# A change to a kernel

A Trainium2 kernel in raw Bass. Each change is traced through the code before it is run; then its result is given, and at the end why.

## The inputs

From the reference program:

~~~python
kernel_name = 'mk_flamingo_gated_d4_seqx_r8_7597c8'
~~~

The reference program's inputs, by name, type and shape:

~~~text
x: float32 [8, 256, 128]
ctx_2048: float32 [8, 64, 256]
mask_BxS2_if0: int32 [8, 64]
mask_BxS2_ik0: int32 [8, 64]
g_xattn: float32 [4]
g_ffn: float32 [4]
L0_xattn_W_in: float32 [128, 128]
L0_xattn_b_in: float32 [128]
L0_xattn_g_res: float32 [128]
L0_xattn_g_init: float32 [256]
L0_ffn_gate_w: float32 [128, 8]
L0_ffn_gate_b: float32 [8]
L0_ffn_w1: float32 [8, 128, 256]
L0_ffn_b1: float32 [8, 256]
L0_ffn_w2: float32 [8, 128, 256]
L0_ffn_b2: float32 [8, 256]
L0_ffn_wg: float32 [8, 256, 256]
L0_ffn_bg: float32 [8, 256]
L0_ffn_w3: float32 [8, 256, 128]
L0_ffn_b3: float32 [8, 128]
L1_xattn_w_qkv: float32 [384, 128]
L1_xattn_w_proj: float32 [128, 128]
L1_xattn_b_proj: float32 [128]
L1_ffn_in_proj_w: float32 [384, 128]
L1_ffn_in_proj_b: float32 [384]
L1_ffn_out_w: float32 [128, 128]
L1_ffn_out_b: float32 [128]
L1_ffn_ln1_g: float32 [128]
L1_ffn_ln1_b: float32 [128]
L1_ffn_router_w: float32 [8, 128]
L1_ffn_router_b: float32 [8]
L1_ffn_w1: float32 [8, 128, 128]
L1_ffn_b1: float32 [8, 128]
L1_ffn_w2: float32 [8, 128, 128]
L1_ffn_b2: float32 [8, 128]
L1_ffn_ln2_g: float32 [128]
L1_ffn_ln2_b: float32 [128]
L2_xattn_b: float32 [1]
L2_ffn_w_router: float32 [8, 128]
L2_ffn_w_gate: float32 [256, 128]
L2_ffn_w_down: float32 [8, 128, 256]
L3_xattn_Wq: float32 [128, 1024]
L3_xattn_Wkv: float32 [256, 2048]
L3_xattn_null_kv: float32 [2, 64]
L3_xattn_Wout: float32 [1024, 128]
L3_xattn_ln_scale: float32 [128]
L3_xattn_ln_bias: float32 [128]
L3_ffn_Wr: float32 [128, 8]
L3_ffn_W1: float32 [8, 128, 512]
L3_ffn_W2: float32 [8, 512, 128]
~~~

## The kernel

This version passes the check below. Parts that the changes do not touch are left out, as marked.

~~~python
import math
from contextlib import ExitStack
import concourse.bass as bass
from concourse import mybir
F32 = mybir.dt.float32
I32 = mybir.dt.int32
BF16 = mybir.dt.bfloat16
ALU = mybir.AluOpType
ACT = mybir.ActivationFunctionType
AX = mybir.AxisListType
P = 128
B, S, D = 8, 256, 128
NT = B * S // P
SC, DC = 64, 256
E = 8
GROUP = 4
NG = NT // GROUP
CHUNK = GROUP * P
EPS = 1e-5
# ... lines 20 to 24 left out
class Arena:
    def __init__(self, tensor, size):
        self.tensor, self.size, self.at = tensor, size, 0
    def take(self, n):
        a = self.at
        self.at += n
        assert self.at <= self.size, (self.at, self.size)
        return self.tensor[:, a:a + n]
class Core:
    def __init__(self, nc, ctx, d):
        self.nc, self.ctx, self.d = nc, ctx, d
        self.psum = ctx.enter_context(nc.psum_tensor("psum", [P, 8, 512], F32))
        self.bank = [self.psum[:, i, :] for i in range(8)]
        self.X = self.sb("X", [P, NT, D])
        self.XN = self.sb("XN", [P, NT, D])
        self.XT = self.sb("XT", [P, NT * P])
        self.stats = self.sb("stats", [P, NT, 6])
        self.moments = self.sb("moments", [P, NT, 2])
        self.veps = self.sb("veps", [P, NT])
        self.rstd = self.sb("rstd", [P, NT])
        self.gates = self.sb("gates", [P, 8])
        self.scratch_tensor = self.sb("scratch", [P, 12544])
# ... lines 47 to 53 stand in the diff
        self.turned_done = self.sem("turned_done")
        self.routers, self.spreads = 0, 0
        self.logits_done, self.shift_done = self.sem("logits_done"), self.sem("shift_done")
        self.exp_done = self.sem("exp_done")
        self.rows_turned, self.rows_copied = self.sem("rows_turned"), self.sem("rows_copied")
        self.bias_products = self.sem("bias_products")
        self.gathered, self.gathered_before = [self.sem("gathered%d" % u) for u in range(NG)], [0] * NG
        self.rank_uses, self.ranks_counted = 0, self.sem("ranks_counted")
        self.dve_chain, self.pool_chain = Chain(self, "dve_chain"), Chain(self, "pool_chain")
# ... lines 63 to 66 left out
    def sb(self, name, shape, dt=F32):
        return self.ctx.enter_context(self.nc.sbuf_tensor(name, shape, dt))
    def sem(self, name):
        return self.ctx.enter_context(self.nc.semaphore(name))
class Chain:
    def __init__(self, c, name):
        self.sem, self.n = c.sem(name), 0
    def link(self, eng, ins):
        eng.wait_ge(self.sem, self.step(ins))
    def step(self, ins):
        self.n += 1
# ... lines 78 to 89 stand in the diff
        self.at += 1
        for j in range(GROUP * g, GROUP * g + GROUP):
            if ready is not None:
                v.wait_ge(ready, j + 1)
            v.bn_stats(c.stats[:, j, :], self.src[:, j, :]).then_inc(c.stats_done, 1)
        for j in range(GROUP * g, GROUP * g + GROUP):
            v.wait_ge(c.stats_done, self.tiles_before + j + 1)
# ... lines 97 to 129 stand in the diff
    def pool_group(self, g_, g):
        c = self.c
        a, b = GROUP * g, GROUP * g + GROUP
        g_.wait_ge(c.moments_done, self.tiles_before + b)
        g_.tensor_scalar(c.veps[:, a:b], c.moments[:, a:b, 1], self.mul, self.add,
                         ALU.mult, ALU.add).then_inc(c.veps_done, 1)
        g_.wait_ge(c.veps_done, self.groups_before + g + 1)
        g_.tensor_tensor(c.rstd[:, a:b], c.veps[:, a:b], c.minus_half[:, a:b],
                         ALU.pow).then_inc(c.rstd_done, 1)
    def pe(self, t):
        self.turn.pe(t)
    def act(self, a):
        self.turn.act(a)
class Turn:
    def __init__(self, c, src, dst, ready, per_group, base=0, banks=(6, 7)):
        self.c, self.src, self.dst, self.ready, self.per_group = c, src, dst, ready, per_group
        self.base, self.banks, self.before = base, banks, NG * c.turns
        c.turns += 1
    def wait(self, eng, groups):
        eng.wait_ge(self.c.turned_done, self.before + groups)
    def pe(self, t):
        for g in range(NG):
            self.pe_group(t, g)
    def pe_group(self, t, g):
        c = self.c
        t.wait_ge(self.ready, self.base + self.per_group * (g + 1))
        if g >= 2:
            self.wait(t, g - 1)
        for i in range(GROUP):
            last = t.transpose(c.bank[self.banks[g % 2]][:, i * P:(i + 1) * P],
                               self.src[:, GROUP * g + i, :], c.ident[:])
        last.then_inc(c.transposed, 1)
    def act(self, a):
        for g in range(NG):
            self.act_group(a, g)
    def act_group(self, a, g):
        c = self.c
        a.wait_ge(c.transposed, self.before + g + 1)
        a.activation(self.dst[:, g * CHUNK:(g + 1) * CHUNK], c.bank[self.banks[g % 2]][:, :],
                     ACT.Copy).then_inc(c.turned_done, 1)
class Steps:
    def __init__(self, c, name, steps):
        self.sem, self.at = c.sem(name), {n: i + 1 for i, n in enumerate(steps.split())}
    def wait(self, eng, step):
        eng.wait_ge(self.sem, self.at[step])
class Load:
    def __init__(self, c, name):
        self.sem, self.parts, self.issued = c.sem(name + "_loaded"), [], False
# ... lines 178 to 180 left out
    def issue(self, eng):
# ... lines 182 to 184 left out
        for dst, src in self.parts:
            eng.dma_start(dst, src).then_inc(self.sem, 16)
    def wait(self, eng):
        eng.wait_ge(self.sem, 16 * len(self.parts))
class Constants:
    def __init__(self, c):
        self.c = c
        c.ident = c.sb("ident", [P, P])
        c.ident16 = c.sb("ident16", [P, P], BF16)
        c.ones = c.sb("ones", [P, P])
        c.half_ones16 = c.sb("half_ones16", [P, P], BF16)
        c.half_upto = c.sb("half_upto", [P, P])
        c.before = c.sb("before", [P, P])
        c.minus_half = c.sb("minus_half", [P, NT])
        c.expert_m8 = c.sb("expert_m8", [P, E])
        c.column = c.sb("column", [P, S])
        c.row64 = c.sb("row64", [P, 2])
        c.head16 = c.sb("head16", [P, 8])
        c.parity = c.sb("parity", [P, 8])
        c.tile8 = c.sb("tile8", [P, NT])
        c.spread8 = c.sb("spread8", [E, P])
        c.decay = c.sb("decay", [P, P])
        c.decayT = c.sb("decayT", [P, P])
        self.own = c.pool_chain
        c.constants_done = c.sem("constants_done")
    def pool(self, g):
        c, own = self.c, self.own
        def select(t, pattern, base, mult, op=ALU.is_ge, fill=0.0):
# ... lines 213 to 248 left out
class DepoolStage:
    def __init__(self, c):
        self.c = c
        sc, d = c.scratch(), c.d
        self.norm = Norm(c, c.X, c.XN, 1.0 + EPS, EPS * EPS, c.XT)
# ... lines 254 to 267 left out
        self.all_added = NG
# ... lines 269 to 274 left out
        self.own = c.dve_chain
# ... lines 276 to 280 left out
    def dve(self, v):
        c, s, own, sm, norm = self.c, self.s, self.own, self.small, self.norm
        norm.stats(v, 0)
        norm.stats(v, 1)
# ... lines 285 to 293 left out
        norm.normalize(v, 0)
        norm.stats(v, 2)
# ... lines 296 to 302 left out
        norm.normalize(v, 1)
# ... lines 304 to 307 left out
        norm.stats(v, 3)
# ... lines 309 to 315 left out
        norm.normalize(v, 2)
# ... lines 317 to 320 left out
        norm.normalize(v, 3)
        for q in range(NG):
            tiles = slice(GROUP * q, GROUP * q + GROUP)
            v.wait_ge(s["product"], q + 1)
            rows = c.X[:, tiles, :].rearrange("p j d -> p (j d)")
            v.scalar_tensor_tensor(rows, c.bank[q][:, :], c.gates[:, 0:1], rows, ALU.mult, ALU.add) \
# ... lines 327 to 333 stand in the diff
        self.norm.pool_group(g, 1)
        self.from_act.wait(g, "square3")
        g.tensor_scalar(sm[:, 5, :], sm[:, 4, :], 1.0 / DC, EPS, ALU.mult, ALU.add) \
            .then_inc(self.from_pool.sem, 1)
        self.from_pool.wait(g, "patch_eps")
        g.tensor_tensor(sm[:, 6, :], sm[:, 5, :], c.minus_half[:, 0:4], ALU.pow) \
            .then_inc(self.from_pool.sem, 1)
        self.norm.pool_group(g, 2)
        self.norm.pool_group(g, 3)
    def act(self, a):
# ... lines 344 to 352 left out
        self.norm.turn.act_group(a, 0)
        self.norm.turn.act_group(a, 1)
# ... lines 355 to 357 left out
        self.norm.turn.act_group(a, 2)
        self.norm.turn.act_group(a, 3)
    def pe(self, t):
        c, s, turn = self.c, self.s, self.norm.turn
# ... lines 362 to 365 left out
        turn.pe_group(t, 0)
        turn.pe_group(t, 1)
# ... lines 368 to 382 left out
        def embed(q):
            turn.wait(t, q + 1)
# ... lines 385 to 400 left out
class Routing:
    def __init__(self, c):
        self.c = c
        self.small = c.sb("routing_small", [P, 16, NT])
        self.wide = c.sb("routing_wide", [P, 8, NT, E])
# ... lines 406 to 419 left out
class Router:
    def __init__(self, c):
        c.routers += 1
        self.c, self.n = c, c.routers
    def pe(self, t, turn, weights):
# ... lines 425 to 429 left out
        self.pe_group(t, NG - 1, turn, weights).then_inc(c.logits_done, 1)
    def pe_group(self, t, g, turn, weights):
        c = self.c
        turn.wait(t, g + 1)
# ... lines 434 to 440 left out
    def softmax(self, v, logits, prob, top):
        c, own, shape = self.c, self.c.dve_chain, (P, NT, E)
        own.link(v, v.tensor_reduce(top, logits, AX.X, ALU.max))
        v.tensor_tensor(prob, logits, bc(top[:, :, None], shape), ALU.subtract).then_inc(c.shift_done, 1)
# ... lines 445 to 451 left out
class ExpertBias:
    def __init__(self, c, table, bias, arena):
        self.c, self.table, self.bias = c, table, bias
        self.turned = arena.take(P)
        self.rows = arena.take(NT * D).rearrange("p (j d) -> p j d", j=NT)
        self.before, self.products_before = 2 * c.spreads, NG * c.spreads
        c.spreads += 1
# ... lines 459 to 461 left out
    def spread_act(self, a):
        c = self.c
        a.wait_ge(c.rows_turned, self.before + 1)
# ... lines 465 to 467 left out
    def pe(self, t):
# ... lines 469 to 471 left out
        t.wait_ge(c.rows_copied, self.before + 2)
# ... lines 473 to 475 left out
    def act(self, a):
        c = self.c
        a.wait_ge(c.rows_turned, self.before + 2)
        a.activation(self.turned, c.bank[4][:, 0:P], ACT.Copy).then_inc(c.rows_copied, 1)
    def dve(self, v, rows, done):
        c = self.c
        for q in range(NG):
            v.wait_ge(c.bias_products, self.products_before + q + 1)
            j = GROUP * q
            v.tensor_tensor(rows[:, j:j + GROUP, :], rows[:, j:j + GROUP, :],
                            c.bank[q][:, :].rearrange("p (j d) -> p j d", d=D), ALU.add).then_inc(done, 1)
class SortedPairStage:
# ... lines 488 to 495 left out
    def __init__(self, c):
        self.c = c
        sc, d = c.scratch(), c.d
        self.norm = Norm(c, c.X, c.XN, 1.0, EPS, c.XT)
# ... lines 500 to 503 left out
        self.all_added = NG + NT
# ... lines 505 to 518 left out
        early.at = R * 1280
# ... lines 520 to 551 left out
        self.own, self.own_pool = c.dve_chain, c.pool_chain
# ... lines 553 to 575 left out
    def dve(self, v):
        c, s, own, r = self.c, self.s, self.own, self.c.routing
# ... lines 578 to 588 left out
        v.tensor_tensor(gap, m2, m1, ALU.subtract).then_inc(c.shift_done, 1)
# ... lines 590 to 593 left out
        count, tiles, even, odd, single, none = (self.counts[:, k, :] for k in range(6))
# ... lines 595 to 630 left out
        for q in range(4):
            at = slice(8 * q, 8 * q + 8)
            v.tensor_tensor(self.place_hot[:, at, :], bc(self.place16[:, None, :], (P, 8, P)),
                            bc(low[:, at][:, :, None], (P, 8, P)), ALU.is_equal).then_inc(self.routed.sem, 1)
# ... lines 635 to 639 left out
        code, pad, back, at = (self.codes[:, k, :] for k in range(4))
# ... lines 641 to 646 left out
        v.tensor_copy(self.gather_at[:], at).then_inc(self.routed.sem, 1)
# ... lines 648 to 677 left out
        def multiply(n):
# ... lines 679 to 681 left out
            rows, at = self.width(n) * P, 2 * self.place(n)
            for k in range(2):
                v.wait_ge(s["second_copied"], 2 * n + k + 1)
                v.scalar_tensor_tensor(self.z[:, n % 2, k, 0:rows], c.bank[n % 2][:, k * self.SLOTS:k * self.SLOTS + rows],
                                       self.block_bias[:, 0, at + k:at + k + 1], self.x2[:, n % 2, k, 0:rows],
# ... lines 687 to 699 left out
        self.bias_sum.dve(v, c.X, s["added"])
        for g in range(NG):
            v.wait_ge(self.loaded[g], 64 * self.uses(g) + 32)
            v.wait_ge(s["added"], NG + GROUP * g)
            for j in range(GROUP * g, GROUP * g + GROUP):
                own.step(v.scalar_tensor_tensor(c.X[:, j, :], self.results[:, 0, j, :], w1[:, j:j + 1], c.X[:, j, :],
                                                ALU.mult, ALU.add))
            for i in range(GROUP):
                j = GROUP * g + i
                v.wait_ge(own.sem, own.n - GROUP + i + 1)
                v.scalar_tensor_tensor(c.X[:, j, :], self.results[:, 1, j, :], w2[:, j:j + 1], c.X[:, j, :],
# ... lines 711 to 717 stand in the diff
                           pattern=[[NT, 2], [1, NT], [0, self.TILES]], base=1, channel_multiplier=0,
                           allow_small_or_imprecise_dtypes=True))
        own.link(g, g.iota(self.row[:], pattern=[[0, 1]], base=0, channel_multiplier=1,
# ... lines 721 to 729 left out
                           channel_multiplier=0, allow_small_or_imprecise_dtypes=True))
        own.link(g, g.iota(self.experts[:], pattern=[[1, E]], base=0, channel_multiplier=0,
                           allow_small_or_imprecise_dtypes=True))
# ... lines 733 to 739 stand in the diff
            if n >= self.RING:
                g.wait_ge(s["turned"], n - self.RING + 1)
            for i in range(self.width(n)):
                at = self.tile(n) + i
                g.indirect_dma_start(self.rows[:, u, i, :], None, self.given,
                                     bass.IndirectOffsetOnAxis(ap=self.gather_at[:, at:at + 1], axis=0),
                                     bounds_check=NT * P - 1, oob_is_err=False).then_inc(self.gathered[u], 16)
        def scatter(n):
            u = n % self.RING
            g.wait_ge(s["out"], n + 1)
            for i in range(self.width(n)):
                at = self.tile(n) + i
                g.indirect_dma_start(self.made, bass.IndirectOffsetOnAxis(ap=self.scatter_at[:, at:at + 1], axis=0),
# ... lines 753 to 763 left out
    def sync(self, sp):
        c, s, d = self.c, self.s, self.c.d
        for q in range(NG):
            self.norm.wait_normed(sp, GROUP * q + GROUP)
            sp.dma_start(self.given.rearrange("(j p) d -> p j d", p=P)[:, GROUP * q:GROUP * q + GROUP, :],
                         c.XN[:, GROUP * q:GROUP * q + GROUP, :]).then_inc(s["stored"], 16)
# ... lines 770 to 789 left out
    def act(self, a):
# ... lines 791 to 798 left out
        def take_rows(n):
            a.wait_ge(s["turned"], n + 1)
# ... lines 801 to 804 left out
        def copy_second(n):
# ... lines 806 to 808 left out
            rows, at = self.width(n) * P, 2 * self.place(n)
# ... lines 810 to 813 left out
        def silu(n):
# ... lines 815 to 817 left out
            rows, at = self.width(n) * P, 2 * self.place(n)
            for k in range(2):
                a.activation(self.act_out[:, n % 2, k, 0:rows], c.bank[4 + n % 2][:, k * self.SLOTS:k * self.SLOTS + rows],
                             ACT.Silu, bias=self.block_bias[:, 2, at + k:at + k + 1]).then_inc(s["silu"], 1)
# ... lines 822 to 832 left out
    def pe(self, t):
# ... lines 834 to 848 left out
        def turn(n):
# ... lines 850 to 855 left out
            last.then_inc(s["turned"], 1)
# ... lines 857 to 904 left out
class HeadsStage:
    H, DH = 16, 8
    SCALE = 8 ** -0.5
    KEYS = S + SC
    VW = 168
    def __init__(self, c):
        self.c, self.all_added = c, NT
        sc, d = c.scratch(), c.d
        self.norm = Norm(c, c.X, c.XN, 1.0, EPS, c.XT)
# ... lines 914 to 951 left out
        c, s, own = self.c, self.s, self.c.pool_chain
# ... lines 953 to 962 left out
    def pool(self, g):
        c, s, own = self.c, self.s, self.c.pool_chain
        self.norm.pool(g)
        c.c2_load.wait(g)
        for b in range(B):
            if b:
                g.wait_ge(s["k_t"], 2 * b)
            own.link(g, g.tensor_copy(self.rest_c, c.C2[0:64, b, 0:D].rearrange("p (h c) -> p h c", c=8)))
            self.split_keys(g, own, self.rest_c, self.KC)
            g.wait_ge(s["split"], 6 * b + 6)
            self.split_keys(g, own, self.rest[:, 1], self.K)
            g.memset(self.K[:, :, 6, 0:3], 1.0).then_inc(s["k_rows"], 1)
            g.wait_ge(s["k_rows"], b + 1)
            if b == 0:
                self.load.wait(g)
                own.link(g, g.tensor_scalar(self.b_proj[:], self.b_proj[:], c.gates[:, 1:2], None, ALU.mult))
                self.norm.wait_normed(g, NT)
                own.link(g, g.tensor_tensor(c.X[:, :, :], c.X[:, :, :], bc(self.b_proj[:, None, :], (P, NT, D)),
                                            ALU.add))
            if b >= 2:
                g.wait_ge(s["av"], 4 * (b - 1))
            for half in range(2):
                rows = c.C2[64 * half:64 * half + 64, b, D:2 * D].rearrange("p (k a c) -> p k a c", a=2, c=8)
                g.tensor_copy(self.vc_rows(half, b % 2)[:, :, 0:8], rows[:, :, half, :]).then_inc(s["values"], 1)
                g.wait_ge(s["values"], 2 * b + half + 1)
    def pe(self, t):
# ... lines 989 to 993 left out
        def project(b, i):
            self.norm.turn.wait(t, b // 2 + 1)
            if b >= 2:
                t.wait_ge(s["added"], 2 * (b - 1))
            elif b == 1:
                self.norm.turn.wait(t, NG)
# ... lines 1000 to 1002 left out
        def turn(rows, i, k, out):
# ... lines 1004 to 1066 left out
        def key_major(b, h):
# ... lines 1068 to 1076 left out
            last.then_inc(s["st"], 1)
        def values(b, j):
            if j == 0:
                if b:
                    t.wait_ge(s["added"], 2 * b)
# ... lines 1082 to 1153 left out
    def act(self, a):
# ... lines 1155 to 1167 left out
        def mask(b):
            a.wait_ge(s["k_t"], 2 * b + 1)
            for q in range(2):
                a.activation(self.KM[:, q:16:2, S:S + SC],
                             bank[2].bitcast(BF16)[:, 0:512].rearrange("p (k t) -> p k t", t=SC), ACT.Copy,
                             scale=c.parity[:, q:q + 1]).then_inc(s["masked"], 1)
            a.wait_ge(s["k_t"], 2 * b + 2)
            for q in range(2):
                a.activation(self.KM[:, 8 + q:16:2, 0:S],
                             bank[1].bitcast(BF16)[:, :].rearrange("p (k t) -> p k t", t=S), ACT.Copy,
                             scale=c.parity[:, q:q + 1]).then_inc(s["masked"], 1)
# ... lines 1179 to 1192 left out
        def exp_own(b, h):
            n = 16 * b + h
            a.wait_ge(s["st"], n + 1)
# ... lines 1196 to 1212 left out
    def dve(self, v):
        c, s = self.c, self.s
        self.norm.dve(v)
        bank, own = c.bank, c.dve_chain
# ... lines 1217 to 1229 left out
        def next_stats(b):
            if b % 2 and self.next is not None:
                v.wait_ge(s["added"], 2 * b + 2)
# ... lines 1233 to 1265 left out
        def take_parts(b, half):
            v.wait_ge(s["parts"], 2 * b + half + 1)
            turned = bank[6 + half]
            c.dve_chain.link(v, v.reciprocal(self.rz, turned.rearrange("p (n k) -> p n k", k=32)[:, :, 8]))
            if b and half == 0:
                v.wait_ge(s["o_t"], b)
            for j in range(2):
                parts = turned[:, j * S:(j + 1) * S].rearrange("p (i r k) -> p i r k", i=2, r=4)
                at = 64 * half + 32 * j
                rz = self.rz[:, 8 * j:8 * j + 8].rearrange("p (i r) -> p i r", i=2)
                v.tensor_tensor(self.O[:, :, at:at + 32].rearrange("p i (r k) -> p i r k", r=4), parts[:, :, :, 0:8],
# ... lines 1277 to 1282 left out
        def add(b):
            v.wait_ge(s["product"], b + 1)
            v.wait_ge(s["values"], 1)
            for i in range(2):
                j = 2 * b + i
                v.scalar_tensor_tensor(c.X[:, j, :], bank[6][:, S + i * P:S + (i + 1) * P],
                                       c.gates[:, 1:2], c.X[:, j, :], ALU.mult, ALU.add).then_inc(s["added"], 1)
        v.wait_ge(s["ones_set"], 1)
        split_queries(0)
        for b in range(B):
# ... lines 1293 to 1303 left out
            for step in range(5):
                split_maxima(b, 1, step)
            if b + 1 < B:
                split_queries(b + 1)
            evacuate(b, 0)
            take_parts(b, 0)
            if b:
# ... lines 1311 to 1316 stand in the diff
    HEADS, DH, T = 16, 8, 8
    SCALE = 8 ** -0.5
    POOL_SCORES, POOL_VALUES = (0, 2, 4, 5, 7), (1, 4, 7)
    def __init__(self, c):
# ... lines 1321 to 1326 stand in the diff
        self.b_out = c.sb("d_b_out", [P, D])
        self.affine = c.sb("d_affine", [P, 4, D])
        self.router_w = c.sb("d_router_w", [P, E])
# ... lines 1330 to 1351 left out
        self.own = c.dve_chain
        self.dve_values = [t for t in range(8) if t not in self.POOL_VALUES]
        self.dve_order = [8 * m + t for m in range(2) for t in self.dve_values]
        self.s = c.signals("d", "qkv qkv_first copied prod scored shifted exp attn prod_v prod_w reduced out residual "
                                "h_affine pick "
                                "hidden gelu result moe added")
        self.ln1 = Norm(c, c.XN, c.XN)
# ... lines 1359 to 1365 stand in the diff
                                 self.qkv[:, 8 * m:8 * m + 8, D:2 * D], ALU.mult)
    def value_products(self, eng, m, t, u):
        w = bc(self.score[:, m, t, :, :][:, :, :, None], (P, 8, 16, 8))
        return eng.tensor_tensor(self.prod[:, u, :].rearrange("p (s h c) -> p s h c", s=8, c=8), w,
                                 self.qkv[:, 8 * m:8 * m + 8, 2 * D:3 * D].rearrange("p s (h c) -> p s h c", c=8),
                                 ALU.mult)
    def pool(self, g):
# ... lines 1373 to 1375 left out
        self.norm.turn.wait(g, NG)
        c.pool_chain.link(g, g.tensor_tensor(c.XN[:, :, :], c.XN[:, :, :], bc(self.b_out[:, None, :], (P, NT, D)),
                                             ALU.add))
        done = []
        for m in range(2):
            g.wait_ge(s["copied" if m else "qkv_first"], 8)
            for t in self.POOL_SCORES:
                if len(done) >= 2:
                    g.wait_ge(s["scored"], done[-2] + 1)
                self.score_products(g, m, t, len(done) % 2).then_inc(s["prod"], 1)
                done.append(8 * m + t)
        g.wait_ge(s["scored"], 16)
        done = []
        for m in range(2):
            g.wait_ge(s["attn"], m + 1)
            for t in self.POOL_VALUES:
                if len(done) >= 2:
                    g.wait_ge(s["reduced"], done[-2] + 1)
                self.value_products(g, m, t, len(done) % 2).then_inc(s["prod_v"], 1)
                done.append(8 * m + t)
        self.ln1.pool(g)
        g.wait_ge(s["reduced"], 16)
        if self.next is not None:
            self.next.prepare(g)
        shift = self.affine[:, 3, :]
        own = c.pool_chain
        own.link(g, g.tensor_scalar(shift, shift, c.gates[:, 5:6], None, ALU.mult))
        own.link(g, g.tensor_tensor(c.X[:, :, :], c.X[:, :, :], bc(shift[:, None, :], (P, NT, D)), ALU.add))
        self.ln2.pool(g)
    def dve(self, v):
        c, s, own, r = self.c, self.s, self.own, self.c.routing
# ... lines 1407 to 1433 left out
        def shift(m):
# ... lines 1435 to 1437 left out
            v.tensor_tensor(score, score, spread, ALU.subtract).then_inc(s["shifted"], 1)
# ... lines 1439 to 1461 left out
        for q in range(NG):
            v.wait_ge(s["out"], q + 1)
            tiles = c.XN[:, GROUP * q:GROUP * q + GROUP, :]
            v.tensor_tensor(tiles, tiles, c.bank[q][:, :].rearrange("p (j d) -> p j d", d=D), ALU.add) \
                .then_inc(s["residual"], 1)
            v.wait_ge(s["residual"], q + 1)
            self.ln1.stats(v, q)
# ... lines 1469 to 1483 left out
        self.bias_sum.dve(v, c.XN, s["moe"])
        for n in range(E * NG):
# ... lines 1486 to 1488 left out
            for i in range(GROUP):
                j = GROUP * q + i
                v.scalar_tensor_tensor(c.XN[:, j, :], c.bank[2 + n % 2][:, i * D:(i + 1) * D],
                                       one[:, j, e:e + 1], c.XN[:, j, :], ALU.mult, ALU.add) \
                    .then_inc(s["moe"], 1)
            if e == E - 1:
                v.wait_ge(s["moe"], NG + GROUP * (n + 1))
                self.ln2.stats(v, q)
        for q in range(NG):
# ... lines 1498 to 1504 stand in the diff
            norm.wait_normed(v, GROUP * q + GROUP)
            self.own.link(v, v.tensor_tensor(tiles, tiles, bc(self.affine[:, k, :][:, None, :], (P, GROUP, D)),
                                             ALU.mult))
            v.tensor_tensor(tiles, tiles, bc(self.affine[:, k + 1, :][:, None, :], (P, GROUP, D)), ALU.add) \
                .then_inc(done, 1)
    def act(self, a):
# ... lines 1511 to 1515 left out
        for m in range(2):
            a.wait_ge(s["shifted"], m + 1)
            a.activation(self.score[:, m], self.score[:, m], ACT.Exp, scale=self.SCALE).then_inc(s["exp"], 1)
# ... lines 1519 to 1532 left out
    def pe(self, t):
# ... lines 1534 to 1536 left out
        self.norm.turn.wait(t, NG)
# ... lines 1538 to 1594 left out
class MaskedStage:
    H, DH = 8, 16
    SCALE = 16 ** -0.5
    def __init__(self, c):
        self.c, self.all_added = c, NT
        sc, d = c.scratch(), c.d
        self.norm = Norm(c, c.X, c.XN, 1.0, EPS, c.XT)
        self.shift = c.sb("e_shift", [P, 1])
        self.mask_in = c.sb("e_mask_in", [P, B * SC], I32)
        self.load = (c.later.add(self.shift[:], d["L2_xattn_b"].partition_broadcast(P))
                     .add(self.mask_in[:], d["seq_mask"].partition_broadcast(P))
                     .add(c.CT[:], d["ctx_T"]))
        sc.take(3200)
        self.keys = sc.take(B * 512).rearrange("p (b h k) -> p b h k", b=B, h=8)
        self.vals = sc.take(B * 136).rearrange("p (b h n) -> p b h n", b=B, h=8)
        self.mask = sc.take(B * SC)
        self.prob = sc.take(3 * 512).rearrange("p (u n) -> p u n", u=3)
        self.probT = sc.take(2 * 512).rearrange("p (u n) -> p u n", u=2)
        self.top = sc.take(2 * 8).rearrange("p (u h) -> p u h", u=2)
        self.rz = sc.take(8)
        self.part = sc.take(D)
        self.head = sc.take(8)
        self.own, self.own_pool = c.dve_chain, c.pool_chain
        self.s = c.signals("e", "operands scores biased topped shifted exp p_t p_turned av added")
    @property
# ... lines 1620 to 1629 stand in the diff
        c.c2_load.wait(g)
        own.link(g, g.tensor_scalar(self.head, c.head16[:], self.SCALE, None, ALU.mult))
# ... lines 1632 to 1640 left out
    def dve(self, v):
        c, s, own = self.c, self.s, self.own
# ... lines 1643 to 1658 left out
        def subtract(j):
            v.wait_ge(s["topped"], j + 1)
            v.tensor_tensor(tile(j), tile(j), bc(self.top[:, j % 2, :][:, :, None], (P, 8, SC)), ALU.subtract) \
                .then_inc(s["shifted"], 1)
        def invert(j):
            v.wait_ge(s["av"], j + 1)
            return own.step(v.reciprocal(self.rz, self.products(j)[:, :, 16]))
        def gate(inverted):
            v.wait_ge(own.sem, inverted)
            return own.step(v.tensor_scalar(self.rz, self.rz, c.gates[:, 2:3], None, ALU.mult))
        def divide(j, gated):
            v.wait_ge(own.sem, gated)
            return own.step(v.tensor_tensor(self.part.rearrange("p (h n) -> p h n", h=8), self.products(j)[:, :, 0:16],
                                            bc(self.rz[:, :, None], (P, 8, 16)), ALU.mult))
        def add(j, divided):
            v.wait_ge(own.sem, divided)
# ... lines 1675 to 1681 stand in the diff
            subtract(j)
        divided = None
        for j in range(NT + 1):
            soft, done = j + 2 < NT, j >= 1
            if soft:
                bias(j + 2)
            if divided is not None:
                add(j - 2, divided)
            if done:
# ... lines 1691 to 1693 left out
            if done:
                gated = gate(inverted)
            if soft:
                subtract(j + 2)
            if done:
# ... lines 1699 to 1702 left out
    def act(self, a):
# ... lines 1704 to 1709 left out
        for j in range(NT):
# ... lines 1711 to 1717 left out
            if self.helped is not None:
                self.helped.keys_act(a, j)
    def pe(self, t):
        c, s = self.c, self.s
        self.norm.pe(t)
        self.norm.turn.wait(t, NG)
# ... lines 1724 to 1730 left out
        def turn(j):
# ... lines 1732 to 1739 left out
        def values(j):
            u = j % 2
            t.wait_ge(s["p_turned"], j + 1)
            if j >= 2:
                t.wait_ge(s["added"], j - 1)
# ... lines 1745 to 1762 left out
class Ranks:
    def __init__(self, c):
        self.c = c
        c.rank_uses += 1
        self.nth = c.rank_uses
        self.own = c.dve_chain
# ... lines 1769 to 1773 left out
        c, own = self.c, self.own
# ... lines 1775 to 1783 left out
class CapacityStage:
    CAPACITY = math.ceil(B * S / E * 1.25)
    def __init__(self, c):
        self.c, self.all_added = c, NT * E
        sc, d = c.scratch(), c.d
        self.norm = Norm(c, c.X, c.XN, 1.0, EPS, c.XT)
        self.router_w = c.sb("f_router_w", [P, E])
        self.w_gate = c.sb("f_w_gate", [P, 256])
        self.w_down = c.late[:, 2048:4096].rearrange("p (k n) -> p k n", k=2)
        self.load = (c.later.add(self.router_w[:], d["L2_ffn_w_router"]).add(self.w_gate[:], d["L2_ffn_w_gate"])
                     .add(self.w_down, d["L2_ffn_w_down"]))
        self.hidden = sc.take(2 * NT * P).rearrange("p (k n) -> p k n", k=2)
        self.own = c.dve_chain
        self.router = Router(c)
        self.ranks = Ranks(c)
        self.s = c.signals("f", "chosen hidden_in hidden result combine added")
    def dve(self, v):
        c, s, own, r = self.c, self.s, self.own, self.c.routing
# ... lines 1802 to 1824 left out
        for q in range(NT // 2):
            v.wait_ge(s["result"], q + 1)
            for e in range(E):
                for i in range(2):
                    j = 2 * q + i
                    if e:
                        v.wait_ge(s["added"], n - 1)
                    bank = c.bank[4 - 4 * (q % 2) + 2 * i + e // 4]
                    v.scalar_tensor_tensor(c.X[:, j, :], bank[:, (e % 4) * D:(e % 4 + 1) * D],
                                           one[:, j, e:e + 1], c.X[:, j, :], ALU.mult, ALU.add) \
                        .then_inc(s["added"], 1)
# ... lines 1836 to 1846 stand in the diff
        self.norm.act(a)
        self.router.act(a, c.routing.table(0))
        for n in range(2 * NG):
# ... lines 1850 to 1853 left out
    def pe(self, t):
        c, s = self.c, self.s
        self.load.wait(t)
        self.router.pe(t, self.norm.turn, self.router_w[:])
# ... lines 1858 to 1864 left out
        for q in range(NT // 2):
# ... lines 1866 to 1869 left out
            if q >= 2:
                t.wait_ge(s["added"], 2 * E * (q - 1))
# ... lines 1872 to 1880 left out
class NullStage:
    H, DH = 16, 64
    SCALE = 64 ** -0.5
    def __init__(self, c):
        self.c, self.all_added = c, NG
        sc, d = c.scratch(), c.d
        ar = Arena(c.arena_tensor, 10240)
        self.norm = Norm(c, c.X, c.XN, 1.0, EPS, c.XT)
# ... lines 1889 to 1908 left out
        room = sc.take(3 * 1040 + 1024)
        self.kv = room[:, 0:4096].rearrange("p (u b a n) -> p u b a n", u=4, b=B, a=2)
# ... lines 1911 to 1917 stand in the diff
    def prepare(self, g):
        c, s = self.c, self.s
# ... lines 1920 to 1954 left out
    def keys_act(self, a, j):
# ... lines 1956 to 1965 left out
        else:
            for q in range(2):
                a.wait_ge(s["folded"], 2 * k + q + 1)
                a.activation(self.keys[:, 4 * q:4 * q + 4, 128 * k:128 * k + 128],
                             c.bank[7 - q][:, :].rearrange("p (b n) -> p b n", b=4), ACT.Copy,
                             scale=self.SCALE).then_inc(s["copied_a"], 1)
    def pool(self, g):
        c, s = self.c, self.s
        self.norm.pool(g)
        shift = self.affine[:, 1, :]
        c.pool_chain.link(g, g.tensor_scalar(shift, shift, c.gates[:, 3:4], None, ALU.mult))
        self.norm.wait_normed(g, NT)
        for j in range(NT):
            g.wait_ge(s["summed"], 2 * (j + 1))
            main = self.prob[:, j % 3, 0:1024].rearrange("p (h k) -> p h k", h=16)
            g.tensor_tensor(main, main, bc(self.sums[:, j % 3, :][:, :, None], (P, 16, 64)), ALU.mult) \
                .then_inc(s["divided"], 1)
            g.tensor_tensor(self.prob[:, j % 3, 1024:1040], self.prob[:, j % 3, 1024:1040],
                            self.sums[:, j % 3, :], ALU.mult).then_inc(s["divided"], 1)
            if j % 2 and j < 2 * NG:
                tiles = c.X[:, GROUP * (j // 2):GROUP * (j // 2) + GROUP, :]
                c.pool_chain.link(g, g.tensor_tensor(tiles, tiles, bc(shift[:, None, :], (P, GROUP, D)), ALU.add))
        self.post.pool(g)
    def pe(self, t):
        c, s, bank = self.c, self.s, self.c.bank
        self.load.wait(t)
        t.wait_ge(self.before.s["added"], self.before.all_added)
# ... lines 1993 to 2032 left out
        self.norm.turn.wait(t, NG)
# ... lines 2034 to 2045 left out
        def turn(j):
# ... lines 2047 to 2077 left out
    def act(self, a):
        c, s, bank = self.c, self.s, self.c.bank
        a.wait_ge(s["nulls"], 1)
        a.activation(self.null_keys, bank[0][:, 0:16], ACT.Copy, scale=self.SCALE).then_inc(s["nulls_copied"], 1)
# ... lines 2082 to 2113 left out
        def copy_result(j):
            a.wait_ge(s["out"], j + 1)
            a.activation(c.XN[:, j, :], bank[4 + j % 2][:, 256:256 + D], ACT.Copy).then_inc(s["out_copied"], 1)
# ... lines 2117 to 2123 left out
    def dve(self, v):
        c, s, own, bank = self.c, self.s, self.own, self.c.bank
# ... lines 2126 to 2144 left out
        def softmax(j):
# ... lines 2146 to 2156 left out
            v.tensor_tensor(main, main_in, bc(top[:, :, None], (P, 16, 64)), ALU.subtract) \
                .then_inc(s["shifted"], 1)
            v.tensor_tensor(null, null_in, top, ALU.subtract).then_inc(s["shifted"], 1)
        def sums(j):
# ... lines 2161 to 2167 left out
            v.tensor_tensor(total, total, self.prob[:, u, 1024:1040], ALU.add).then_inc(s["summed"], 1)
            v.wait_ge(s["summed"], 2 * j + 1)
            v.reciprocal(total, total).then_inc(s["summed"], 1)
# ... lines 2171 to 2175 left out
        for j in range(NT):
# ... lines 2177 to 2180 left out
            if j % GROUP == 1 and j > GROUP:
                self.post.stats(v, j // GROUP - 1, s["out_copied"])
        for q in range(self.post.at, NG):
            self.post.stats(v, q, s["out_copied"])
        for q in range(NG):
# ... lines 2186 to 2192 stand in the diff
    TILES = CAPACITY // P
    def __init__(self, c):
        self.c, self.all_added = c, NT
        sc, d = c.scratch(), c.d
        assert self.CAPACITY == self.TILES * P
        self.norm = Norm(c, c.X, c.XN, 1.0, EPS, c.XT)
        self.router_w = c.sb("h_router_w", [P, E])
        self.w1 = c.wide[:, :].rearrange("p (e n) -> p e n", e=E)
        self.w2 = c.late[:, :].rearrange("p (e k d) -> p e k d", e=E, k=4)
        self.load = c.later.add(self.router_w[:], d["L3_ffn_Wr"])
        self.expert_load = Load(c, "h_experts").add(self.w1, d["L3_ffn_W1"].rearrange("e d f -> d e f"))
        for e in range(E):
            self.expert_load.add(self.w2[:, e], d["L3_ffn_W2"][e].rearrange("(k f) d -> f k d", k=4))
        self.taken = c.nc.dram_tensor("slots_in", (self.SLOTS, D), F32).ap()
        self.given = c.nc.dram_tensor("slots_out", (self.SLOTS, D), F32).ap()
        self.rows = sc.take(NT * D).rearrange("p (j d) -> p j d", j=NT)
        self.hidden = sc.take(2 * 1024).rearrange("p (u k n) -> p u k n", u=2, k=4)
        self.results = sc.take(NT * D).rearrange("p (j d) -> p j d", j=NT)
        self.scatter_at = c.sb("h_scatter_at", [P, NT], I32)
        self.gather_at = c.sb("h_gather_at", [P, NT], I32)
        self.own = c.dve_chain
        self.router = Router(c)
        self.ranks = Ranks(c)
        self.s = c.signals("h", "cleared chosen slots scattered fetched hidden_in hidden_a "
                                "hidden_v result copied stored added")
        self.gathered = c.gathered
        self.slot_turn = Turn(c, self.rows, c.XT, self.s["fetched"], 0, 16 * NG)
# ... lines 2220 to 2224 left out
    def pool(self, g):
        c, s = self.c, self.s
        self.norm.pool(g)
        g.wait_ge(s["slots"], 1)
        g.wait_ge(s["cleared"], 16 * NT)
        for j in range(NT):
            g.indirect_dma_start(self.taken, bass.IndirectOffsetOnAxis(ap=self.scatter_at[:, j:j + 1], axis=0),
                                 c.XN[:, j, :], None, bounds_check=self.SLOTS - 1, oob_is_err=False) \
                .then_inc(s["scattered"], 16)
        g.wait_ge(s["stored"], 16 * E)
        for j in range(NT):
            g.indirect_dma_start(self.rows[:, j, :], None, self.given,
                                 bass.IndirectOffsetOnAxis(ap=self.gather_at[:, j:j + 1], axis=0),
                                 bounds_check=self.SLOTS - 1, oob_is_err=False) \
                .then_inc(self.gathered[j // GROUP], 16)
# ... lines 2240 to 2251 left out
    def dve(self, v):
        c, s, own, r = self.c, self.s, self.own, self.c.routing
# ... lines 2254 to 2279 left out
        for j in range(NT):
            v.wait_ge(self.gathered[j // GROUP], c.gathered_before[j // GROUP] + 16 * GROUP)
            v.scalar_tensor_tensor(c.X[:, j, :], self.rows[:, j, :], weight[:, j:j + 1], c.X[:, j, :],
                                   ALU.mult, ALU.add).then_inc(s["added"], 1)
# ... lines 2284 to 2339 left out
def build(nc, d, out):
    with ExitStack() as ctx:
# ... lines 2342 to 2361 left out
        stages = []
        for kind in KINDS[:STAGES]:
            stages.append(kind(c))
            stages[-1].before = stages[-2] if len(stages) > 1 else None
            stages[-1].next = None
            if len(stages) > 1:
                stages[-2].next = stages[-1]
        block = ctx.enter_context(nc.Block())
        dispatch = [st for st in stages if isinstance(st, DispatchStage)]
        @block.sync
        def _(sp):
            c.gate_load.issue(sp)
            x_load.issue(sp)
            for n, st in enumerate(stages):
                if n == 2:
                    c2_load.issue(sp)
                st.load.issue(sp)
            for st in stages:
                if isinstance(st, SortedPairStage):
                    st.sync(sp)
            for st in dispatch:
                st.clear(sp)
                if st.before is not None:
                    sp.wait_ge(st.before.before.s["result"], NT // 2)
                    sp.wait_ge(st.before.s["kv"], 16)
                st.expert_load.issue(sp)
                st.sync(sp)
            for g in range(NG):
                last = stages[-1]
                sp.wait_ge(last.s["added"], last.all_added * (g + 1) // NG)
# ... lines 2392 to 2395 left out
        def _(g):
# ... lines 2397 to 2399 left out
            for st in stages:
                st.pool(g)
        @block.scalar
        def _(a):
            for st in stages:
                st.act(a)
        @block.vector
# ... lines 2407 to 2421 stand in the diff
    import concourse.bacc as bacc
    from concourse.bass_utils import run_bass_kernel_spmd
    given = {n: np.asarray(a) for n, a in inputs.items()}
# ... lines 2425 to 2464 left out
~~~

## The check

Each version is built for the chip and then run in the instruction-level simulator with its race detector on. The run must end, and the outputs must be finite and agree with the reference within bounds. A version can fail by a data race, a semaphore race, a deadlock, NaN or inf, wrong values, a read of memory that it has not written, or a refusal by the build. The simulator fills memory that was never written with NaN and refuses most reads of bytes that still belong to an earlier tile.

## Change 1, to the kernel above

~~~diff
--- before.py
+++ after.py
@@ -47,7 +47,7 @@
         self.C = self.sb("C", [P, 4, DC])
         self.CT = self.sb("CT", [P, 2, B * SC])
         self.C2 = self.sb("C2", [P, B, DC])
-        self.norms = self.turns = 0
+        self.norms = self.normals = self.turns = 0
         self.stats_done, self.moments_done = self.sem("stats_done"), self.sem("moments_done")
         self.veps_done, self.rstd_done = self.sem("veps_done"), self.sem("rstd_done")
         self.normed, self.transposed = self.sem("normed"), self.sem("transposed")
@@ -78,12 +78,13 @@
         ins.then_inc(self.sem, 1)
         return self.n
 class Norm:
-    def __init__(self, c, src, dst, mul=1.0, add=EPS, turned=None):
+    def __init__(self, c, src, dst, mul=1.0, add=EPS, turned=None, summed=False):
         self.c, self.src, self.dst, self.mul, self.add = c, src, dst, mul, add
-        self.tiles_before, self.groups_before = NT * c.norms, NG * c.norms
+        self.tiles_before, self.groups_before, self.normed_before = NT * c.norms, NG * c.norms, NT * c.normals
         c.norms += 1
-        self.at = 0
-        self.turn = Turn(c, dst, turned, c.normed, GROUP, self.tiles_before) if turned is not None else None
+        c.normals += 0 if summed else 1
+        self.at = self.normed = 0
+        self.turn = Turn(c, dst, turned, c.normed, GROUP, self.normed_before) if turned is not None else None
     def stats(self, v, g, ready=None):
         c = self.c
         assert g == self.at
@@ -97,33 +98,35 @@
             v.bn_aggr(c.moments[:, j, :], c.stats[:, j, :]).then_inc(c.moments_done, 1)
     def normalize(self, v, g):
         c = self.c
+        assert g == self.normed
+        self.normed += 1
         v.wait_ge(c.rstd_done, self.groups_before + g + 1)
         for j in range(GROUP * g, GROUP * g + GROUP):
             v.tensor_scalar(self.dst[:, j, :], self.src[:, j, :], c.moments[:, j, 0:1],
                             c.rstd[:, j:j + 1], ALU.subtract, ALU.mult).then_inc(c.normed, 1)
     def add_to(self, v, g, scale, sums, done):
-        c = self.c
+        c, own = self.c, self.c.dve_chain
         v.wait_ge(c.rstd_done, self.groups_before + g + 1)
         tiles = range(GROUP * g, GROUP * g + GROUP)
         for j in tiles:
-            v.scalar_tensor_tensor(self.dst[:, j, :], self.src[:, j, :], c.moments[:, j, 0:1], scale,
-                                   ALU.subtract, ALU.mult).then_inc(c.normed, 1)
-        for j in tiles:
-            v.wait_ge(c.normed, self.tiles_before + j + 1)
+            own.step(v.scalar_tensor_tensor(self.dst[:, j, :], self.src[:, j, :], c.moments[:, j, 0:1], scale,
+                                            ALU.subtract, ALU.mult))
+        for i, j in enumerate(tiles):
+            v.wait_ge(own.sem, own.n - GROUP + i + 1)
             last = v.scalar_tensor_tensor(sums[:, j, :], self.dst[:, j, :], c.rstd[:, j:j + 1], sums[:, j, :],
                                           ALU.mult, ALU.add)
         last.then_inc(done, 1)
     def dve(self, v, ready=None):
-        done = 0
         for g in range(self.at, NG):
-            self.stats(v, g, ready)
-            if g:
-                self.normalize(v, done)
-                done += 1
-        for g in range(done, NG):
+            self.follow(v, g, ready)
+        for g in range(self.normed, NG):
             self.normalize(v, g)
+    def follow(self, v, g, ready=None):
+        self.stats(v, g, ready)
+        if g:
+            self.normalize(v, g - 1)
     def wait_normed(self, eng, tiles):
-        eng.wait_ge(self.c.normed, self.tiles_before + tiles)
+        eng.wait_ge(self.c.normed, self.normed_before + tiles)
     def pool(self, g_):
         for g in range(NG):
             self.pool_group(g_, g)
@@ -327,7 +330,7 @@
                 .then_inc(s["added"], 1)
             if self.next is not None:
                 v.wait_ge(s["added"], q + 1)
-                self.next.norm.stats(v, q)
+                self.next.norm.follow(v, q)
     def pool(self, g):
         c, sm = self.c, self.small
         self.norm.pool_group(g, 0)
@@ -711,7 +714,7 @@
                                        ALU.mult, ALU.add).then_inc(s["added"], 1)
             if self.next is not None:
                 v.wait_ge(s["added"], NG + GROUP * (g + 1))
-                self.next.norm.stats(v, g)
+                self.next.norm.follow(v, g)
     def pool(self, g):
         c, s, own = self.c, self.s, self.own_pool
         own.link(g, g.iota(self.code16[:, :, :].rearrange("p (i j) t -> p i j t", i=2),
@@ -733,7 +736,7 @@
         g.tensor_copy(self.place16[:], c.column[:, 0:P]).then_inc(s["tables"], 1)
         self.norm.pool(g)
         if self.next is not None:
-            g.wait_ge(self.before.s["added"], self.before.all_added)
+            self.norm.wait_normed(g, NT)
             self.next.prepare(g)
         def gather(n):
             u = n % self.RING
@@ -1311,6 +1314,9 @@
                 next_stats(b - 1)
         evacuate(B - 1, 1)
         take_parts(B - 1, 1)
+        if self.next is not None:
+            for g in range(self.next.norm.at):
+                self.next.norm.normalize(v, g)
         add(B - 1)
         next_stats(B - 1)
 class AcrossStage:
@@ -1321,6 +1327,7 @@
         self.c, self.all_added = c, NG
         sc, d = c.scratch(), c.d
         self.norm = Norm(c, c.X, c.XN, 1.0, EPS, c.XT)
+        self.norm.turn.banks = (4, 5)
         self.Win = c.sb("d_Win", [P, 3 * D])
         self.Wout = c.sb("d_Wout", [P, D])
         self.b_in = c.sb("d_b_in", [P, 3 * D])
@@ -1359,7 +1366,7 @@
         self.h_turn = Turn(c, c.XN, c.XT, self.s["h_affine"], 1)
         self.router = Router(c)
         self.bias_sum = ExpertBias(c, c.routing.table(2), self.b2[:], sc2)
-        self.ln2 = Norm(c, c.XN, c.XN)
+        self.ln2 = Norm(c, c.XN, c.XN, summed=True)
     def score_products(self, eng, m, t, u):
         q = bc(self.qkv[:, 8 * m + t, 0:D][:, None, :], (P, 8, D))
         return eng.tensor_tensor(self.prod[:, u, :].rearrange("p (s n) -> p s n", s=8), q,
@@ -1498,7 +1505,7 @@
             self.ln2.add_to(v, q, self.affine[:, 2, :], c.X, s["added"])
             if self.next is not None:
                 v.wait_ge(s["added"], q + 1)
-                self.next.norm.stats(v, q)
+                self.next.norm.follow(v, q)
     def scale_shift(self, v, norm, k, done):
         for q in range(NG):
             tiles = self.c.XN[:, GROUP * q:GROUP * q + GROUP, :]
@@ -1620,10 +1627,10 @@
     def helped(self):
         return self.next.next if self.next is not None else None
     def pool(self, g):
+        self.norm.pool(g)
         if self.helped is not None:
-            g.wait_ge(self.before.s["added"], self.before.all_added)
+            self.norm.wait_normed(g, NT)
             self.helped.zero_others(g, self.helped.kv_keys)
-        self.norm.pool(g)
     def prepare(self, g):
         c, s, own = self.c, self.s, self.own_pool
         self.load.wait(g)
@@ -1675,7 +1682,7 @@
             v.tensor_tensor(c.X[:, j, :], c.X[:, j, :], self.part, ALU.add).then_inc(s["added"], 1)
             if j % GROUP == GROUP - 1 and self.next is not None:
                 v.wait_ge(s["added"], j + 1)
-                self.next.norm.stats(v, j // GROUP)
+                self.next.norm.follow(v, j // GROUP)
         for j in range(2):
             bias(j)
             largest(j)
@@ -1836,11 +1843,11 @@
                     n += 1
             if q % 2 and self.next is not None:
                 v.wait_ge(s["added"], n)
-                self.next.norm.stats(v, q // 2)
+                self.next.norm.follow(v, q // 2)
     def pool(self, g):
         self.norm.pool(g)
         if self.next is not None:
-            g.wait_ge(self.before.s["added"], self.before.all_added)
+            self.norm.wait_normed(g, NT)
             self.next.prepare(g)
     def act(self, a):
         c, s = self.c, self.s
@@ -1911,7 +1918,7 @@
         self.prob = room[:, 0:3120].rearrange("p (u n) -> p u n", u=3)
         self.probT = room[:, 3120:4144]
         self.own, self.zeros = c.dve_chain, 0
-        self.post = Norm(c, c.XN, c.XN, 1.0, 1.0e-6)
+        self.post = Norm(c, c.XN, c.XN, 1.0, 1.0e-6, summed=True)
         self.s = c.signals("g", "zeroed null_set nulls nulls_copied kv kv_even kv_odd folded copied_a copied_b "
                                 "scores null_scores  shifted exp summed divided p_t p_turned out "
                                 "out_copied added")
@@ -2186,7 +2193,7 @@
             self.post.add_to(v, q, self.affine[:, 0, :], c.X, s["added"])
             if self.next is not None:
                 v.wait_ge(s["added"], q + 1)
-                self.next.norm.stats(v, q)
+                self.next.norm.follow(v, q)
 class DispatchStage:
     CAPACITY = math.ceil(B * S * 1.0 / E)
     SLOTS = E * CAPACITY
@@ -2407,15 +2414,11 @@
         def _(v):
             x_load.wait(v)
             v.wait_ge(c.gates_done, 1)
-            for n, st in enumerate(stages):
-                if n:
-                    v.wait_ge(stages[n - 1].s["added"], stages[n - 1].all_added)
+            for st in stages:
                 st.dve(v)
         @block.tensor
         def _(t):
             for st in stages:
-                if st.before is not None:
-                    t.wait_ge(st.before.s["added"], st.before.all_added)
                 st.pe(t)
 def kernel(**inputs):
     import numpy as np
~~~

### Trace

**Step 1. The hunks in order.**
- Core: new Python counter `normals`.
- Norm: `normed_before` counts only norms that are not `summed`. `normalize` asserts its order. `add_to` signals on `dve_chain` instead of `c.normed`. New `follow` does stats(g), then normalize(g-1).
- Depool, SortedPair, Across, Masked, Capacity, Null: `next.norm.stats` becomes `follow`, so XN is written during the previous stage.
- SortedPair, Masked and Capacity pools: the wait on `before.s["added"]` becomes `wait_normed(g, NT)`. Masked also runs `norm.pool` first.
- Heads: three normalizes before `add(B - 1)`. Across: first turn moves to banks 4 and 5.
- `ln2` and `post` become `summed=True`.
- The general waits on the previous stage's `added` go from VectorE and TensorE.

**Step 2. Does the `normed` count still line up?** The printed Norms of one stage sequence are built as Depool, SortedPair, Heads, Across norm, ln1, ln2, Masked, Capacity, Null, post, Dispatch, if KINDS has that order (it is left out). ln2 and post no longer increment `normed` and no longer advance `normals`. The bases are 0, 16, 32, 48, 64, then Masked 80, Capacity 96, Null 112, Dispatch 128. Each real norm increments 16 times, and all 16 precede the next norm's, because a stage's own `norm.dve` finishes group 3 before its tail calls `follow` on the next. Turn's base is `self.normed_before`, set before Turn is built. The counts match.

**Step 3. `add_to`.** Four `own.step` calls raise `own.n` from N to N+4. The waits are N+4-4+i+1 = N+1 to N+4, one per product. No other step falls between, and all `dve_chain` increments come from VectorE. The same-engine read-after-write, for which the vector page of the Trainium skill demands a semaphore, stays guarded.

**Step 4. `follow` by hand.** g=0: stats only, `at`=1. g=1: stats(1), normalize(0). g=3: stats(3), normalize(2), giving `at`=4, `normed`=3. The next stage's `norm.dve` runs an empty first loop and then normalize(3). For Heads, next_stats of b=1, 3, 5 has run before the tail, so `at`=3 and the new loop normalizes 0, 1, 2; `next_stats(B - 1)` then does stats(3), and Across normalizes 3. Depool's explicit order 0, 1, 2, 3 meets the new assertion.

**Step 5. Do moments or rstd get overwritten under a reader?** Across q=1: add_to(1) reads `moments` and `rstd` of group 1; VectorE waits `added` 2; stats(1) of Masked rewrites group 1; normalize(0) reads group 0 of Masked's moments. Pool rewrites rstd group 1 only after `moments_done`. XN group 0 was last read by add_to(0), whose completion `v.wait_ge(s["added"], q + 1)` covers. No overlap appears.

**Step 6. Can normalize(g-1) deadlock on Pool?** It needs the next stage's `pool_group`, so Pool must have left the current stage.
- Depool: its pool ends with its own groups. SortedPair's pool then makes tables before `norm.pool`; lines 721 to 729 are left out.
- SortedPair: Pool's gathers and scatters depend on work before the final adds, since VectorE waits `loaded[g]` for them.
- Heads: Pool's last trip b=7 waits `k_t` 14, `split` 48, `av` 24, all met before take_parts of b=7.
- Across: `ln2.pool` needs all ln2 stats, done before add_to(0). Masked's pool now begins with `norm.pool`.
- Masked: `wait_normed(NT)` is met in Masked's own norm.dve; `zero_others` formerly ran ahead of `norm.pool`, so it cannot need Masked's normalized data. Capacity's pool follows.
- Capacity: `next.prepare` must end before Null's `norm.pool`. Lines 1920 to 1954 are left out; a wait there on Null's TensorE work would close a cycle, but none is printed.
- Null: `post.pool` ends before add_to(3).

No printed cycle is found.

**Step 7. Does `wait_normed(NT)` replace the old Pool wait?** Masked's normalize(3) follows stats(3), which VectorE issues after `added` reaches 4 for Across. For Capacity it follows `added` 16 of Masked. For SortedPair it follows Depool's 4. Each is at least as late as the removed wait.

**Step 8. Is the removed VectorE wait covered?** The last `follow` waits Depool 4, SortedPair 4+16=20, Masked 16, Capacity n=128, Across and Null 4. Heads' next_stats(7) waits 16. All equal `all_added`.

**Step 9. XN written early: who still reads it?** SortedPair's SP stores of XN complete before its gathers' results reach the final adds. Masked and Capacity read XN through the transposes, completed before their products. In Depool normalize(0) comes after product 2; group 0 was transposed before embed(0). Heads' projections wait on turned XT. Closed for printed readers.

**Step 10. TensorE without its wait: banks.** The PSUM page makes any two engines on one bank and quadrant a collision.
- Heads to Across: transposes may start after normalize(0), while `add(B - 1)` reads bank 6. `self.norm.turn.banks = (4, 5)` keeps them off it; take_parts on bank 7 is earlier on VectorE. Work after `turn.wait(t, NG)` needs normalize(3), hence after the add.
- Depool to SortedPair: VectorE still reads banks 2 and 3 while transposes fill 6 and 7. Early router logits or bias spreading may also run; their banks are left out.
- SortedPair to Heads: bank reads by `bias_sum.dve` precede all `follow` calls.
- Across to Masked: `moe` reads of banks 2 and 3 precede add_to.
- Masked to Capacity: transposes go to 6 and 7 while products(14) and (15) are read. `products` is unseen, but `keys_act` uses `c.bank[7 - q]` during the same loop, which suggests those two banks are not the products'. Logit bank unseen.
- Capacity to Null: the results use banks 0 to 7, yet Null keeps `t.wait_ge(self.before.s["added"], self.before.all_added)`.
- Null to Dispatch: the tail reads XN and X, no PSUM; post.stats waited `out_copied`.

**Step 11. XT.** ScalarE writes XT after `transposed`, and the TensorE page says matmuls complete in program order, so the previous stage's XT reads are over.

**Step 12. Weighing.** No printed line fails. The riskiest access is Across's early transposes beside `add(B - 1)`, closed by the banks (4, 5) line. The leftover risk is a PSUM conflict of router logits with Depool's or Masked's last bank reads, in unprinted lines; after that, a hidden wait in `prepare`. The forecast is that the version passes.

Verdict before the run: it passes the check (chance of passing: 73 in 100).

### Result

The version passed the check. It also gave the right result on a Trainium2 chip.

## Why change 1 passed

A near version failed with a data race:

~~~text
RaceCondition: Single-core race (core 0)
READ(XN) without proper synchronization with prior op WRITE(XN) which is DVE instruction #1126, but this READ is only synchronized with DVE instructions through #1122.
[cut]
~~~

From that version to this one:

~~~diff
--- before.py
+++ after.py
@@ -48,5 +48,5 @@
         self.CT = self.sb("CT", [P, 2, B * SC])
         self.C2 = self.sb("C2", [P, B, DC])
-        self.norms = self.turns = 0
+        self.norms = self.normals = self.turns = 0
         self.stats_done, self.moments_done = self.sem("stats_done"), self.sem("moments_done")
         self.veps_done, self.rstd_done = self.sem("veps_done"), self.sem("rstd_done")
@@ -79,10 +79,11 @@
         return self.n
 class Norm:
-    def __init__(self, c, src, dst, mul=1.0, add=EPS, turned=None):
+    def __init__(self, c, src, dst, mul=1.0, add=EPS, turned=None, summed=False):
         self.c, self.src, self.dst, self.mul, self.add = c, src, dst, mul, add
-        self.tiles_before, self.groups_before = NT * c.norms, NG * c.norms
+        self.tiles_before, self.groups_before, self.normed_before = NT * c.norms, NG * c.norms, NT * c.normals
         c.norms += 1
+        c.normals += 0 if summed else 1
         self.at = self.normed = 0
-        self.turn = Turn(c, dst, turned, c.normed, GROUP, self.tiles_before) if turned is not None else None
+        self.turn = Turn(c, dst, turned, c.normed, GROUP, self.normed_before) if turned is not None else None
     def stats(self, v, g, ready=None):
         c = self.c
@@ -105,12 +106,12 @@
                             c.rstd[:, j:j + 1], ALU.subtract, ALU.mult).then_inc(c.normed, 1)
     def add_to(self, v, g, scale, sums, done):
-        c = self.c
+        c, own = self.c, self.c.dve_chain
         v.wait_ge(c.rstd_done, self.groups_before + g + 1)
         tiles = range(GROUP * g, GROUP * g + GROUP)
         for j in tiles:
-            v.scalar_tensor_tensor(self.dst[:, j, :], self.src[:, j, :], c.moments[:, j, 0:1], scale,
-                                   ALU.subtract, ALU.mult).then_inc(c.normed, 1)
-        for j in tiles:
-            v.wait_ge(c.normed, self.tiles_before + j + 1)
+            own.step(v.scalar_tensor_tensor(self.dst[:, j, :], self.src[:, j, :], c.moments[:, j, 0:1], scale,
+                                            ALU.subtract, ALU.mult))
+        for i, j in enumerate(tiles):
+            v.wait_ge(own.sem, own.n - GROUP + i + 1)
             last = v.scalar_tensor_tensor(sums[:, j, :], self.dst[:, j, :], c.rstd[:, j:j + 1], sums[:, j, :],
                                           ALU.mult, ALU.add)
@@ -126,5 +127,5 @@
             self.normalize(v, g - 1)
     def wait_normed(self, eng, tiles):
-        eng.wait_ge(self.c.normed, self.tiles_before + tiles)
+        eng.wait_ge(self.c.normed, self.normed_before + tiles)
     def pool(self, g_):
         for g in range(NG):
@@ -1366,5 +1367,5 @@
         self.router = Router(c)
         self.bias_sum = ExpertBias(c, c.routing.table(2), self.b2[:], sc2)
-        self.ln2 = Norm(c, c.XN, c.XN)
+        self.ln2 = Norm(c, c.XN, c.XN, summed=True)
     def score_products(self, eng, m, t, u):
         q = bc(self.qkv[:, 8 * m + t, 0:D][:, None, :], (P, 8, D))
@@ -1918,5 +1919,5 @@
         self.probT = room[:, 3120:4144]
         self.own, self.zeros = c.dve_chain, 0
-        self.post = Norm(c, c.XN, c.XN, 1.0, 1.0e-6)
+        self.post = Norm(c, c.XN, c.XN, 1.0, 1.0e-6, summed=True)
         self.s = c.signals("g", "zeroed null_set nulls nulls_copied kv kv_even kv_odd folded copied_a copied_b "
                                 "scores null_scores  shifted exp summed divided p_t p_turned out "
~~~

The easiest place to break is `add_to` in Across and Null, because `follow` now runs the next norm's `normalize` between `add_to` calls. It holds through `v.wait_ge(own.sem, own.n - GROUP + i + 1)`, which waits for exactly the four products that `add_to` just stepped.

The near version put those products on `c.normed` and waited for `self.tiles_before + j + 1`. Counted from that norm's base: `add_to(0)` gives 4, `add_to(1)` gives 8, `normalize(0)` inside `follow(1)` gives 12. The products of `add_to(2)` are increments 13 to 16, but its waits ask for 9 to 12, which `normalize(0)` has already met. Each read of `self.dst`, which is XN, can then pass four writes early. The message shows a write #1126 covered only through #1122, a gap of four, so this is the likely pair; whether it lies in `ln2` or `post` is not named.

The deciding rule is the counting in the code. The VectorE page adds that a same-engine read-after-write needs a semaphore. `summed=True` and `normed_before` keep the remaining counts consistent now that these products leave `c.normed`.

The trace in hindsight. The forecast was right. Step 3 decided it: waits N+1 to N+4 fit the four products. Step 2 supports it by taking `ln2` and `post` out of the `normed` count. Neither step spelled out that the old waits would be met by `normalize(0)`, and step 12 ranked Across's early transposes as riskier.



Step 6 rested on left-out lines for `prepare`. Step 10 rested on left-out banks for router logits and bias spreading, and guessed at Masked's `products`. Step 9's claim about the SP stores also leans on left-out lines. The passing run shows that no hidden wait in `prepare` closes a cycle. Step 12's doubt was a PSUM conflict; none was reported in the passing run. The chip run gave the right result.

To carry over. When a change interleaves two users of one cumulative semaphore on one engine, recount which increment meets each wait; a wait whose base assumes that the first user finishes before the second starts can be met by the wrong instructions.
